# A change to a kernel

A Trainium2 kernel in raw Bass. Each change is traced through the code before it is run; then its result is given, and at the end why.

## The inputs

From the reference program:

~~~python
kernel_name = 'mk_macaron_d1_jaxref_r8_c8e35f'
_drawn_inputs = setup_inputs
def setup_inputs(seed: int=0):
    np.random.seed(seed)
    _w = jnp.asarray
    def _L0_attn_setup():
        import jax, jax.numpy as jnp
        import numpy as np
        DIM = 128
        def _circ_conv(x, key):
            D = x.shape[-1]
            return jnp.fft.irfft(jnp.fft.rfft(x, axis=-1) * jnp.fft.rfft(key), n=D, axis=-1)
        def _circ_corr(x, key):
            D = x.shape[-1]
            return jnp.fft.irfft(jnp.fft.rfft(x, axis=-1) * jnp.conj(jnp.fft.rfft(key)), n=D, axis=-1)
        key = jax.random.key(seed)
        k0, k1, k2 = jax.random.split(key, 3)
        B, T, D = (4, 256, DIM)
        x = jax.random.normal(k0, (B, T, D), dtype=jnp.float32)
        bind_key = jax.random.normal(k1, (D,), dtype=jnp.float32) * 0.02
        unbind_key = jax.random.normal(k2, (D,), dtype=jnp.float32) * 0.02
        gate = jnp.ones((1,), dtype=jnp.float32)
        decay = jnp.asarray(0.9, dtype=jnp.float32)
        return {'x': x, 'bind_key': bind_key, 'unbind_key': unbind_key, 'gate': gate, 'decay': decay}
    _L0_attn_in = _L0_attn_setup()
    def _L0_ffn_setup():
        import jax, jax.numpy as jnp
        import numpy as np
        B, T, C, H, E = (1, 32, 128, 256, 8)
        STD = 0.02
        key = jax.random.key(seed)
        ks = jax.random.split(key, 8)
        f32 = jnp.float32
        return {'x': jax.random.normal(ks[0], (B, T, C), f32), 'up': jax.random.normal(ks[1], (E, H, C), f32) * STD, 'gate': jax.random.normal(ks[2], (E, H, C), f32) * STD, 'down': jax.random.normal(ks[3], (E, C, H), f32) * STD, 'router': jax.random.normal(ks[4], (E, C), f32) * STD, 'w_up_s': jax.random.normal(ks[5], (H, C), f32) * STD, 'w_gate_s': jax.random.normal(ks[6], (H, C), f32) * STD, 'w_down_s': jax.random.normal(ks[7], (C, H), f32) * STD}
    _L0_ffn_in = _L0_ffn_setup()
    _d = {'L0_attn_x': _L0_attn_in['x'], 'L0_attn_bind_key': _L0_attn_in['bind_key'], 'L0_attn_unbind_key': _L0_attn_in['unbind_key'], 'L0_attn_gate': _L0_attn_in['gate'], 'L0_attn_decay': _L0_attn_in['decay'], 'L0_ffn_up': _L0_ffn_in['up'], 'L0_ffn_gate': _L0_ffn_in['gate'], 'L0_ffn_down': _L0_ffn_in['down'], 'L0_ffn_router': _L0_ffn_in['router'], 'L0_ffn_w_up_s': _L0_ffn_in['w_up_s'], 'L0_ffn_w_gate_s': _L0_ffn_in['w_gate_s'], 'L0_ffn_w_down_s': _L0_ffn_in['w_down_s']}
    _x0 = _d['L0_attn_x']
    _d['L0_attn_x'] = jax.random.normal(jax.random.fold_in(jax.random.key(seed), 1), (16, 256, 128), dtype=_x0.dtype)
    del _x0
    return _d
def setup_inputs(seed=0):
    import zlib
    import numpy as np
    out = dict(_drawn_inputs(seed))
    spreads = {}
    factors = {'L0_ffn_up': 8.0,
     'L0_ffn_gate': 8.0,
     'L0_ffn_down': 8.0,
     'L0_ffn_router': 8.0,
     'L0_ffn_w_up_s': 8.0,
     'L0_ffn_w_gate_s': 8.0,
     'L0_ffn_w_down_s': 8.0}
    for name, (base, spread) in spreads.items():
        noise = np.random.default_rng([zlib.crc32(name.encode()), seed]).standard_normal(out[name].shape)
        drawn = base * np.exp(spread * noise) if base else spread * noise
        out[name] = jnp.asarray(drawn.astype(out[name].dtype))
    for name, factor in factors.items():
        out[name] = (out[name] * factor).astype(out[name].dtype)
    return out
~~~

## The kernel

This version passes the check below. Parts that the changes do not touch are left out, as marked.

~~~python
from contextlib import ExitStack
import concourse.bass as bass
from concourse import mybir
ALU = mybir.AluOpType
ACT = mybir.ActivationFunctionType
AX = mybir.AxisListType
F32 = mybir.dt.float32
BF16 = mybir.dt.bfloat16
I32 = mybir.dt.int32
P = 128
C = 128
E = 8
SHARED = E
H = 256
HH = H // P
B, T = 16, 256
N = B * T
NT = N // P
TPG = 4
G = NT // TPG
GC = TPG * P
ROW = C + 4
CAP = N + P
X_LOADS = ((0, 1), (1, 2), (2, 4), (4, G))
NB = NT + E - 1
NBL = NB + 1
PADS_SP = 5
WR = 4
FETCH = 3
BU = 8
PAIRS = BU // 2
DUMP = N + E * P
EPS = 1e-05
LOADS = NBL // BU
ROUTE_STEPS = 7
RSTD_STEPS = 4
TAB_STEPS = 15
N_CONST = 10
N_TABLE_CONST = 6 + BU
def slot_blocks(s):
    return len(range(s, NB, BU))
def ahead(j, s):
    return not isinstance(j, int) or j * BU + s + 3 < NBL
def with_blocks(eng, step):
    for s in range(BU):
        step(0, s)
    with eng.Fori(1, NB // BU) as j:
        for s in range(BU):
            step(j, s)
    for b in range(NB // BU * BU, NB):
        step(b // BU, b % BU, more=b + 1 < NB)
def build(nc, x_in, gu_in, dn_in, router_in, bind_in, unbind_in, gate_in, decay_in, out):
    x_dram = x_in.rearrange("b t c -> (b t) c").rearrange("(i p) c -> p i c", p=P)
    out_dram = out.rearrange("b t c -> (b t) c").rearrange("(i p) c -> p i c", p=P)
    dispatched = nc.dram_tensor("dispatched", [E * CAP, ROW], F32, kind="Internal")
    returned = nc.dram_tensor("returned", [DUMP * (E + 1), C], F32, kind="Internal")
    returned_tiles = returned[0:N, :].rearrange("(i p) c -> p i c", p=P)
    with ExitStack() as ctx:
        def sb(name, shape, dt=F32):
            return ctx.enter_context(nc.sbuf_tensor(name, shape, dt))
        def sem(name):
            return ctx.enter_context(nc.semaphore(name))
        gu = sb("gu", [P, E + 1, 2 * H])
        dn = sb("dn", [P, E + 1, HH, C])
        routerT = sb("routerT", [P, E])
        ident = sb("ident", [P, P])
        before = sb("before", [P, P], BF16)
# ... lines 68 to 80 left out
        mix = sb("mix", [P, C])
        gate = sb("gate", [P, 1])
        decay = sb("decay", [P, 2])
        keep = sb("keep", [P, GC])
        xres = sb("xres", [P, NT, C])
        xn = sb("xn", [P, NT, ROW])
        xa = sb("xa", [P, 2 * TPG, C])
        back = sb("back", [P, NT, C])
        xnT = sb("xnT", [P, 2, GC])
        scanned = sb("scanned", [P, 2, GC])
        st = {k: sb("st_" + k, [P, TPG, 6]) for k in "fa"}
        mv = {k: sb("mv_" + k, [P, NT, 2]) for k in "fa"}
        var = {k: sb("var_" + k, [P, TPG]) for k in "fa"}
        mr = {k: sb("mr_" + k, [P, TPG]) for k in "fa"}
        scale = {k: sb("scale_" + k, [P, NT]) for k in "fa"}
# ... lines 96 to 131 left out
        bank = [ctx.enter_context(nc.psum_tensor(f"bank{i}", [P, GC], F32)) for i in range(8)]
        tp = {"f": bank[0], "a": bank[1]}
        rt = bank[2]
        o_ps = bank[3]
        g_ps, u_ps = [bank[4], bank[6]], [bank[5], bank[7]]
        LOG, RANK, TOT = slice(0, 32), slice(32, 64), slice(64, 64 + E)
# ... lines 138 to 149 left out
        xnT_ready = sem("xnT_ready")
# ... lines 151 to 155 left out
        gu_done = sem("gu_done")
        silu_done, mult_done = sem("silu_done"), sem("mult_done")
        down_done, half_done = sem("down_done"), sem("half_done")
# ... lines 159 to 161 left out
        x1_done, scan_done, mixed = sem("x1_done"), sem("scan_done"), sem("mixed")
        selfed, x2_done = sem("selfed"), sem("x2_done")
# ... lines 164 to 168 left out
        blk_gu, blk_silu, blk_mul = sem("blk_gu"), sem("blk_silu"), sem("blk_mul")
        blk_dn, blk_y = sem("blk_dn"), sem("blk_y")
        x3_done, stored = sem("x3_done"), sem("stored")
        block = ctx.enter_context(nc.Block())
        def tiles(buf, k):
            return buf[:, k * TPG:(k + 1) * TPG, :]
        def cols(buf, k):
            return buf[:, k * TPG:(k + 1) * TPG]
        def tile(buf, i):
            return buf[:, bass.ds(i, 1), :].rearrange("p a c -> p (a c)")
        def by_tile(ap):
            return ap.rearrange("p (t e) -> p t e", t=TPG)
        def valid(k):
            return 0 <= k < G
        def is_int(j):
            return isinstance(j, int)
        def steps(body, lag, ahead):
            for k in range(-ahead, G + lag):
                body(k)
        def expert_of(digits, b):
            return digits >> 3 * ((b - FETCH) % BU) & E - 1
        def load_digits(eng, i):
            return eng.value_load(tab_exp[0:1, bass.ds(i, 1)], min_val=0, max_val=E ** BU - 1)
        def send_pads(eng, experts):
            for e in experts:
                row = eng.value_load(pad_row[0:1, e:e + 1], min_val=0, max_val=E * CAP - P)
                eng.dma_start(dispatched[bass.ds(row, P), :], pads[:, e, :]).then_inc(pad_sent, 16)
        def stand(eng):
            eng.nop(nofuse=True)
        def wait_pos(eng, s, value):
            if not (isinstance(value, int) and value <= 0):
                eng.wait_ge(s, value)
        @block.sync
        def _(sp):
            def load_x(i):
                lo, hi = X_LOADS[i]
                sp.dma_start(xres[:, lo * TPG:hi * TPG, :], x_dram[:, lo * TPG:hi * TPG, :]).then_inc(x_in[i], 16)
            load_x(0)
            load_x(1)
            sp.dma_start(routerT[:], router_in).then_inc(small_in, 16)
            sp.dma_start(gu[:, SHARED, :], gu_in[:, SHARED, :]).then_inc(shared_in, 16)
            sp.dma_start(dn[:, SHARED, :, :], dn_in[:, SHARED, :, :]).then_inc(shared_in, 16)
            load_x(2)
            for key, hank in ((bind_in, hank_b), (unbind_in, hank_u)):
# ... lines 213 to 216 left out
            load_x(3)
            sp.dma_start(gu[:, 0:E, :], gu_in[:, 0:E, :]).then_inc(experts_in, 16)
            sp.dma_start(dn[:, 0:E, :, :], dn_in[:, 0:E, :, :]).then_inc(experts_in, 16)
            def block_row(b):
                return sp.value_load(tab_row[0:1, bass.ds(b, 1)], min_val=0, max_val=E * CAP - P)
            def load_block(f, j, s, row=None):
                b = j * BU + s
                wait_pos(sp, blk_turn, f * (NBL // 2) + (j - 1) * PAIRS + s // 2 + 1)
                stand(sp)
                first_use = isinstance(j, int) and j == 0
                wait_pos(sp, blk_tok, f * NB if first_use else f * NB + b - BU + 1)
                stand(sp)
                if row is None:
                    row = block_row(b)
                sp.dma_start(xs[:, s, :], dispatched[bass.ds(row, P), :]).then_inc(blk_in[s], 16)
            sp.wait_ge(table_const, N_TABLE_CONST)
            for f in range(2):
# ... lines 234 to 246 left out
                for k in range(G):
                    sp.dma_start(tiles(back, k), returned_tiles[:, k * TPG:(k + 1) * TPG, :]).then_inc(back_in[k], 16)
            sp.wait_ge(stored, 16 * G)
        @block.gpsimd
        def _(pool):
            chained = [0]
            small = dict(allow_small_or_imprecise_dtypes=True)
            def chain(ins):
                chained[0] += 1
                ins.then_inc(const_chain, 1)
                pool.wait_ge(const_chain, chained[0])
# ... lines 258 to 280 left out
            def scatter(f, k):
                pool.wait_ge(slotted, f * G + k + 1)
                for i in range(k * TPG, (k + 1) * TPG):
                    nc.gpsimd.indirect_dma_start(
                        dispatched[:, :], bass.IndirectOffsetOnAxis(slot[:, i:i + 1], 0),
                        xn[:, i, :], None, bounds_check=last_row).then_inc(sent, 16)
            def first_ffn(k):
                if valid(k + 2):
                    rstd("f", k + 2, k + 2)
                if valid(k):
                    scatter(0, k)
            def middle(k):
                if valid(k + 4):
                    rstd("a", k + 4, k + 4)
                if valid(k + 2):
                    rstd("f", G + k + 2, k + 2)
                if valid(k):
                    scatter(1, k)
            def experts(f):
                def tokens(j, s):
                    pool.wait_ge(blk_in[s], (f * LOADS + j + 1) * 16)
                    wait_pos(pool, blk_out[s], (f * slot_blocks(s) + j) * 16)
                    nc.gpsimd.tensor_tensor(token[:, s:s + 1], xs[:, s, C:C + 1].bitcast(I32),
                                            to_replica[:, bass.ds(j * BU + s, 1)], ALU.add).then_inc(blk_tok, 1)
                def send(j, s):
                    pool.wait_ge(blk_tok, f * NB + j * BU + s + 1)
                    pool.wait_ge(blk_y, f * NB + j * BU + s + 1)
                    stand(pool)
                    nc.gpsimd.indirect_dma_start(
                        returned[:, :], bass.IndirectOffsetOnAxis(token[:, s:s + 1], 0),
                        ey[:, s, :], None, bounds_check=last_back).then_inc(blk_out[s], 16)
                def step(j, s, more=True):
                    if more:
                        tokens(j + (s + 1) // BU, (s + 1) % BU)
                    send(j, s)
                pool.wait_ge(table_ready, f + 1)
                tokens(0, 0)
                with_blocks(pool, step)
# ... lines 319 to 339 left out
            chain(nc.gpsimd.memset(pads[:], 0.0))
            nc.gpsimd.iota(pads[:, :, C:C + 1].bitcast(I32), [[P, E], [0, 1]], base=N, channel_multiplier=1,
                           **small).then_inc(table_const, 1)
            for k in range(1, G):
                first_ffn(k)
            experts(0)
            steps(middle, 0, 4)
            experts(1)
        @block.scalar
        def _(act):
            def norm(kind, n, k, dst, at):
                act.wait_ge(rstd_done[kind], (n + 1) * RSTD_STEPS)
                for t in range(TPG):
                    i = k * TPG + t
                    last = nc.scalar.activation(dst[:, at * TPG + t, 0:C], xres[:, i, :], ACT.Identity,
                                                bias=shift[kind][:, i:i + 1], scale=scale[kind][:, i:i + 1])
                last.then_inc(normed[kind], 1)
            def add_self(k):
                act.wait_ge(normed["a"], k + 1)
                for i in range(k * TPG, (k + 1) * TPG):
                    last = nc.scalar.activation(xres[:, i, :], xres[:, i, :], ACT.Identity,
                                                bias=shift["a"][:, i:i + 1], scale=scale_more[:, i:i + 1])
                last.then_inc(selfed, 1)
            def evac_rows(n):
                act.wait_ge(turned["f"], n + 1)
                wait_pos(act, gu_done, (n - 1) * HH)
                nc.scalar.activation(xnT[:, n % 2, :], tp["f"][:], ACT.Copy).then_inc(xnT_ready, 1)
            def silu_half(n, h):
                act.wait_ge(gu_done, n * HH + h + 1)
                wait_pos(act, mult_done, (n - 1) * HH + h + 1)
                nc.scalar.activation(sg[:, h, :], g_ps[h][:], ACT.Silu).then_inc(silu_done, 1)
            def front(f, k):
                n = f * G + k
                if valid(k):
                    evac_rows(n)
                if f == 1 and valid(k + 2):
                    add_self(k + 2)
                if valid(k + 1):
                    norm("f", n + 1, k + 1, xn, k + 1)
                if valid(k - 1):
                    silu_half(n - 1, 0)
                if f == 1 and valid(k + 3):
                    wait_pos(act, turned["a"], k + 2)
                    norm("a", k + 3, k + 3, xa, (k + 3) % 2)
                if valid(k - 1):
                    silu_half(n - 1, 1)
                if k == G - 1:
                    act.wait_ge(pads_at, f + 1)
                    send_pads(act, range(PADS_SP, E))
            def experts(f):
                def evac_pair(j, pair):
                    act.wait_ge(blk_turn, f * LOADS * PAIRS + j * PAIRS + pair + 1)
                    n = j * BU + pair * 2 - 2
                    wait_pos(act, blk_gu, f * NB if isinstance(n, int) and n < 2 else f * NB + n)
                    nc.scalar.activation(xsT[:, pair % 2, :, :],
                                         bank[pair % 2][:, 0:2 * P].rearrange("p (s c) -> p s c", s=2),
                                         ACT.Copy).then_inc(blk_xT, 1)
                def silu(b, r):
                    act.wait_ge(blk_gu, f * NB + b + 1)
                    wait_pos(act, blk_mul, f * NB + b - WR + 1)
                    nc.scalar.activation(eg[:, r, :], bank[4 + r][:, 0:H], ACT.Silu).then_inc(blk_silu, 1)
                def copy_up(b, r, e):
                    wait_pos(act, blk_gu, f * NB + b - WR + 1)
                    stand(act)
                    nc.scalar.activation(wgu[:, r, :], tile(gu, e), ACT.Copy).then_inc(blk_wgu, 1)
                def step(j, s, more=True):
                    b = j * BU + s
                    if s == 0:
                        digits[0] = load_digits(act, j + 1)
                    if more:
                        silu(b + 1, (s + 1) % WR)
                    if is_int(j) and b == 0:
                        evac_pair(0, 1)
                    if not is_int(j) or b + FETCH < NB:
                        copy_up(b + FETCH, (s + FETCH) % WR, expert_of(digits[0], s + FETCH))
                    if s % 2 and ahead(j, s):
                        evac_pair(j + (s + 3) // BU, (s + 3) % BU // 2)
                wait_pos(act, blk_gu, f * NB)
                act.wait_ge(experts_in, 16 * 2)
                act.wait_ge(table_ready, f + 1)
                digits = [load_digits(act, 0)]
                for b in range(FETCH):
                    copy_up(b, b, expert_of(digits[0], b))
                evac_pair(0, 0)
                silu(0, 0)
                with_blocks(act, step)
            def first_ffn(k):
                front(0, k)
                if k == 0:
                    act.wait_ge(small_in, 16 * 5)
                    nc.scalar.activation(decay[:, 1:2], decay[:, 0:1], ACT.Tanh, scale=0.5).then_inc(tanh_done, 1)
            steps(first_ffn, 1, 1)
            experts(0)
            steps(lambda k: front(1, k), 1, 3)
            experts(1)
            for k in range(G):
                act.wait_ge(x3_done, k + 1)
                act.dma_start(out_dram[:, k * TPG:(k + 1) * TPG, :], tiles(xres, k)).then_inc(stored, 16)
        @block.vector
        def _(dve):
            def stats_of(kind, n, k):
                wait_pos(dve, stats[kind], n)
                for t in range(TPG):
                    moments(kind, k, t)
                aggregate(kind, n, k)
            def moments(kind, k, t):
                nc.vector.bn_stats(st[kind][:, t, :], xres[:, k * TPG + t, :]).then_inc(bn_done[kind], 1)
            def aggregate(kind, n, k):
                dve.wait_ge(bn_done[kind], (n + 1) * TPG)
                for t in range(TPG):
                    last = nc.vector.bn_aggr(mv[kind][:, k * TPG + t, :], st[kind][:, t, :])
                last.then_inc(stats[kind], 1)
            def add_half(k, what, done):
                nc.vector.scalar_tensor_tensor(out=tiles(xres, k), in0=what, scalar=0.5, in1=tiles(xres, k),
                                               op0=ALU.mult, op1=ALU.add).then_inc(done, 1)
            def add_back(f, k, done):
                dve.wait_ge(back_in[k], 16 * (f + 1))
                add_half(k, tiles(back, k), done)
            def scan(k):
                dve.wait_ge(turned["a"], k + 1)
                wait_pos(dve, mixed, k - 1)
                nc.vector.tensor_tensor_scan(scanned[:, k % 2, :], keep[:], tp["a"][:], 0.0, ALU.mult,
                                             ALU.add).then_inc(scan_done, 1)
            def add_retrieved(k):
                dve.wait_ge(mixed, k + 1)
                dve.wait_ge(selfed, k + 1)
                nc.vector.tensor_tensor(tiles(xres, k), by_tile(o_ps[:]), tiles(xres, k), ALU.add).then_inc(x2_done, 1)
                dve.wait_ge(x2_done, k + 1)
            def mult(n, h):
                dve.wait_ge(silu_done, n * HH + h + 1)
                wait_pos(dve, down_done, n - 1)
                nc.vector.tensor_tensor(hs[:, n % 2, h, :], sg[:, h, :], u_ps[h][:], ALU.mult).then_inc(mult_done, 1)
            def add_shared(n, k):
                dve.wait_ge(down_done, n + 1)
                add_half(k, by_tile(o_ps[:]), half_done)
            def choose(n, q, kind, m, k):
                step = [0]
                def link(ins):
                    step[0] += 1
                    ins.then_inc(route, 1)
                    if valid(k) and step[0] <= TPG:
                        moments(kind, k, step[0] - 1)
                    dve.wait_ge(route, n * ROUTE_STEPS + step[0])
                lg, pr, one = by_tile(rt[:, LOG]), by_tile(prefer[:]), chosen[:, q, 0:TPG, :]
                dve.wait_ge(logits, n + 1)
                wait_pos(dve, route, n * ROUTE_STEPS)
                if valid(k):
                    wait_pos(dve, stats[kind], m)
                link(nc.vector.tensor_reduce(top[:], lg, AX.X, ALU.max))
                link(nc.vector.tensor_tensor(cand[:], lg, top[:].unsqueeze(2).to_broadcast([P, TPG, E]), ALU.is_ge))
                link(nc.vector.tensor_tensor(cand[:], cand[:], pr, ALU.mult))
                link(nc.vector.tensor_reduce(first[:], cand[:], AX.X, ALU.max))
                link(nc.vector.tensor_tensor(one, pr, first[:].unsqueeze(2).to_broadcast([P, TPG, E]), ALU.is_equal))
                with nc.allow_low_precision("whole numbers up to NT"):
                    nc.vector.tensor_reduce(chosen[:, 1 - q, TPG, :], chosen[:, q, :, :].rearrange("p t e -> p e t"),
                                            AX.X, ALU.add).then_inc(route, 1)
                if valid(k):
                    aggregate(kind, m, k)
            def place_rows(n, k, q):
                dve.wait_ge(ranked, n + 1)
                wait_pos(dve, slotted, n)
                nc.vector.tensor_tensor(place[:], by_tile(rt[:, RANK]), chosen[:, q, 0:TPG, :],
                                        ALU.mult).then_inc(route, 1)
                if valid(k - 1):
                    mult(n - 1, 1)
                dve.wait_ge(route, (n + 1) * ROUTE_STEPS)
                with nc.allow_low_precision("whole numbers"):
                    nc.vector.tensor_reduce(cols(slot, k), place[:], AX.X, ALU.add).then_inc(slotted, 1)
            def front(f, k):
                n, q = f * G + k, k % 2
                kind, later = ("f", k + 2) if f == 0 else ("a", k + 4)
                if f == 0 and valid(later):
                    load = [i for i, (lo, hi) in enumerate(X_LOADS) if lo <= later < hi][0]
                    dve.wait_ge(x_in[load], 16)
                if valid(k):
                    choose(n, q, kind, later, later)
                elif valid(later):
                    stats_of(kind, later, later)
                if k == G:
                    tables()
                if valid(k - 1):
                    mult(n - 1, 0)
                if f == 1 and valid(k + 2):
                    add_retrieved(k + 2)
                    stats_of("f", n + 2, k + 2)
                if valid(k):
                    place_rows(n, k, q)
                elif valid(k - 1):
                    mult(n - 1, 1)
                if k == G - 1:
                    pads_behind(f)
                if k == G + 1:
                    first_weights(f)
                if valid(k - 2):
                    add_shared(n - 2, k - 2)
                if k == G - 1:
                    block_experts()
            def middle(k):
                if valid(k + 2):
                    scan(k + 2)
                if valid(k + 4):
                    add_back(0, k + 4, x1_done)
                    dve.wait_ge(x1_done, k + 5)
                front(1, k)
            def pads_behind(f):
                dve.wait_ge(totals, f + 1)
                if f == 0:
                    dve.wait_ge(table_const, N_TABLE_CONST)
                wait_pos(dve, table_ready, f)
                nc.vector.tensor_tensor(pad_row[:], rt[:, TOT], pad_base[:], ALU.add).then_inc(pads_at, 1)
            tab_steps = [0]
            def link(ins):
                tab_steps[0] += 1
                ins.then_inc(tabs, 1)
                dve.wait_ge(tabs, tab_steps[0])
            def block_experts():
                tot = rt[:, TOT]
                link(nc.vector.tensor_scalar(n_up[:], tot, float(P - 1), None, ALU.add))
                link(nc.vector.tensor_scalar(n_blk[:], n_up[:], P.bit_length() - 1, None, ALU.logical_shift_right))
                link(nc.vector.tensor_copy(blk[:], n_blk[:]))
                link(nc.vector.tensor_tensor(blk_upto[:], upto[:], blk[:].unsqueeze(1).to_broadcast([P, E, E]),
                                             ALU.mult))
                link(nc.vector.tensor_reduce(blk_end[:], blk_upto[:], AX.X, ALU.add))
                link(nc.vector.tensor_scalar(last_blk[:], blk_end[:, E - 1:E], -1.0, None, ALU.add))
                link(nc.vector.tensor_scalar(real_blk[:], block_no[:], last_blk[:], None, ALU.min))
                link(nc.vector.tensor_tensor(past[:], real_blk[:].unsqueeze(2).to_broadcast([P, NBL, E]),
                                             blk_end[:].unsqueeze(1).to_broadcast([P, NBL, E]), ALU.is_ge))
                link(nc.vector.tensor_reduce(blk_exp[:, BU - FETCH:BU - FETCH + NBL], past[:], AX.X, ALU.add))
                link(nc.vector.tensor_scalar(unused[:], blk[:], float(-P), float(CAP), ALU.mult, ALU.add))
            def tables():
                link(nc.vector.tensor_tensor(past_n[:], past[:], unused[:].unsqueeze(1).to_broadcast([P, NBL, E]),
                                             ALU.mult))
                link(nc.vector.tensor_reduce(blk_from[:], past_n[:], AX.X, ALU.add))
                link(nc.vector.scalar_tensor_tensor(out=to_replica[:], in0=real_blk[:], scalar=float(-DUMP),
                                                    in1=block_dump[:], op0=ALU.mult, op1=ALU.add))
                link(nc.vector.tensor_tensor(packed[:], blk_exp[:].rearrange("p (j s) -> p j s", s=BU),
                                             digit[:].unsqueeze(1).to_broadcast([P, LOADS + 1, BU]), ALU.mult))
                with nc.allow_low_precision("whole numbers below 2 ** 24"):
                    link(nc.vector.tensor_reduce(tab_exp[:], packed[:], AX.X, ALU.add))
                nc.vector.scalar_tensor_tensor(out=tab_row[:], in0=real_blk[:], scalar=float(P), in1=blk_from[:],
                                               op0=ALU.mult, op1=ALU.add).then_inc(table_ready, 1)
            def copy_down(f, b, r, e):
                wait_pos(dve, blk_dn, f * NB + b - WR + 1)
                stand(dve)
                nc.vector.tensor_copy(wdn[:, r, :], tile(dn[:].rearrange("p e h c -> p e (h c)"),
                                                         e)).then_inc(blk_wdn, 1)
            def first_weights(f):
                wait_pos(dve, blk_dn, f * NB)
                dve.wait_ge(experts_in, 16 * 2)
                dve.wait_ge(table_ready, f + 1)
                digits = load_digits(dve, 0)
                for b in range(FETCH):
                    copy_down(f, b, b, expert_of(digits, b))
            def experts(f):
                def mul(b, r):
                    dve.wait_ge(blk_silu, f * NB + b + 1)
                    wait_pos(dve, blk_dn, f * NB + b - WR + 1)
                    nc.vector.tensor_tensor(eh[:, r, :], eg[:, r, :], bank[4 + r][:, H:2 * H],
                                            ALU.mult).then_inc(blk_mul, 1)
                def evac_y(j, s):
                    dve.wait_ge(blk_dn, f * NB + j * BU + s + 1)
                    wait_pos(dve, blk_out[s], 16 * (f * slot_blocks(s) + j))
                    nc.vector.tensor_copy(ey[:, s, :], bank[2 + s % 2][:, 0:C]).then_inc(blk_y, 1)
                def step(j, s, more=True):
                    b = j * BU + s
                    if s == 0:
                        digits[0] = load_digits(dve, j + 1)
                    if more:
                        mul(b + 1, (s + 1) % WR)
                    if not is_int(j) or b > 1:
                        evac_y(j + (s - 2) // BU, (s - 2) % BU)
                    if not is_int(j) or b + FETCH < NB:
                        copy_down(f, b + FETCH, (s + FETCH) % WR, expert_of(digits[0], s + FETCH))
                digits = [None]
                mul(0, 0)
                with_blocks(dve, step)
                for b in range(NB - 2, NB):
                    evac_y(b // BU, b % BU)
            def prepare_attention():
                dve.wait_ge(mix_raw, 1)
                nc.vector.tensor_scalar(mix[:], tp["a"][:, 0:C], gate[:], None, ALU.mult).then_inc(setup, 1)
                dve.wait_ge(tanh_done, 1)
                nc.vector.tensor_scalar(decay[:, 0:1], decay[:, 1:2], 0.5, 0.5, ALU.mult, ALU.add).then_inc(setup, 1)
                nc.vector.memset(keep[:], 1.0).then_inc(setup, 1)
                dve.wait_ge(setup, 3)
                nc.vector.tensor_scalar(keep[:], keep[:], decay[:, 0:1], None, ALU.mult).then_inc(setup, 1)
                dve.wait_ge(setup, 4)
                nc.vector.memset(keep[:].rearrange("p (b t) -> p b t", t=T)[:, :, 0], 0.0).then_inc(setup, 1)
                dve.wait_ge(setup, 5)
            def first_ffn(k):
                front(0, k)
                if k == 0:
                    prepare_attention()
            steps(first_ffn, 2, 2)
            nc.vector.memset(chosen[:, 0, TPG, :], 0.0).then_inc(setup, 1)
            experts(0)
            steps(middle, 2, 4)
            experts(1)
            for k in range(G):
                add_back(1, k, x3_done)
        @block.tensor
        def _(pe):
            def turn(kind, n, src, at, free):
                pe.wait_ge(normed[kind], n + 1)
                wait_pos(pe, free, n)
                for t in range(TPG):
                    last = nc.tensor.transpose(tp[kind][:, t * P:(t + 1) * P], src[:, at * TPG + t, 0:C], ident[:])
                last.then_inc(turned[kind], 1)
            def gate_up(n, h):
                pe.wait_ge(xnT_ready, n + 1)
                wait_pos(pe, mult_done, (n - 1) * HH + h + 1)
                for ps, at in ((g_ps[h], h * P), (u_ps[h], H + h * P)):
                    last = nc.tensor.matmul(ps[:], gu[:, SHARED, at:at + P], xnT[:, n % 2, :], start=True, stop=True)
                last.then_inc(gu_done, 1)
            def down(n):
                pe.wait_ge(mult_done, (n + 1) * HH)
                for t in range(TPG):
                    for h in range(HH):
                        last = nc.tensor.matmul(o_ps[:, t * C:(t + 1) * C], hs[:, n % 2, h, t * P:(t + 1) * P],
                                                dn[:, SHARED, h, :], start=(h == 0), stop=(h == HH - 1))
                last.then_inc(down_done, 1)
            def front(f, k):
                n, q = f * G + k, k % 2
                if valid(k - 1):
                    gate_up(n - 1, 0)
                if valid(k):
                    pe.wait_ge(xnT_ready, n + 1)
                    wait_pos(pe, route, n * ROUTE_STEPS)
                    for t in range(TPG):
                        last = nc.tensor.matmul(rt[:, t * E:(t + 1) * E], xnT[:, q, t * P:(t + 1) * P], routerT[:],
                                                start=True, stop=True)
                    last.then_inc(logits, 1)
                if valid(k + 1):
                    turn("f", n + 1, xn, k + 1, xnT_ready)
                if f == 1 and valid(k + 2):
                    pe.wait_ge(scan_done, k + 3)
                    if valid(k - 3):
                        pe.wait_ge(half_done, n - 2)
                    for t in range(TPG):
                        last = nc.tensor.matmul(o_ps[:, t * C:(t + 1) * C], scanned[:, q, t * P:(t + 1) * P],
                                                mix[:], start=True, stop=True)
                    last.then_inc(mixed, 1)
                if valid(k - 1):
                    gate_up(n - 1, 1)
                if valid(k):
                    pe.wait_ge(route, n * ROUTE_STEPS + ROUTE_STEPS - 1)
                    if k == G - 1:
                        count_all()
                    ranks = by_tile(rt[:, RANK])
                    nc.tensor.matmul(ranks, before[:], chosen[:, q, 0:TPG, :], start=True, stop=False)
                    for t in range(TPG - 1):
                        nc.tensor.matmul(ranks[:, t + 1:TPG, :], ones[:],
                                         chosen[:, q, t:t + 1, :].to_broadcast([P, TPG - 1 - t, E]),
                                         start=False, stop=False)
                    nc.tensor.matmul(ranks, ones[:], chosen[:, q, TPG:TPG + 1, :].to_broadcast([P, TPG, E]),
                                     start=False, stop=False)
                    nc.tensor.matmul(ranks, ones[:], region[:].unsqueeze(1).to_broadcast([P, TPG, E]),
                                     start=False, stop=True).then_inc(ranked, 1)
                if valid(k - 2):
                    if f == 1 and valid(k + 2):
                        pe.wait_ge(x2_done, k + 3)
                    else:
                        wait_pos(pe, half_done, n - 2)
                    down(n - 2)
                if f == 1 and valid(k + 3):
                    turn("a", k + 3, xa, 1 - q, scan_done)
            def count_all():
                nc.tensor.matmul(rt[:, TOT], ones[:], chosen[:, G % 2, TPG, :], start=True,
                                 stop=True).then_inc(totals, 1)
            def experts(f):
                def turn_pair(j, pair):
                    n = f * LOADS * PAIRS + j * PAIRS + pair
                    wait_pos(pe, blk_xT, n - 1)
                    for s in (2 * pair, 2 * pair + 1):
                        pe.wait_ge(blk_in[s], (f * LOADS + j + 1) * 16)
                        last = nc.tensor.transpose(bank[pair % 2][:, s % 2 * P:(s % 2 + 1) * P], xs[:, s, 0:C],
                                                   ident[:])
                    last.then_inc(blk_turn, 1)
                def gate_up_block(j, s):
                    b = j * BU + s
                    pe.wait_ge(blk_xT, f * LOADS * PAIRS + j * PAIRS + s // 2 + 1)
                    pe.wait_ge(blk_wgu, f * NB + b + 1)
                    wait_pos(pe, blk_mul, f * NB + b - WR + 1)
                    for i in range(2 * HH):
                        last = nc.tensor.matmul(bank[4 + s % WR][:, i * P:(i + 1) * P],
                                                wgu[:, s % WR, i * P:(i + 1) * P], xsT[:, s // 2 % 2, s % 2, :],
                                                start=True, stop=True)
                    last.then_inc(blk_gu, 1)
                def down_block(b, s):
                    pe.wait_ge(blk_mul, f * NB + b + 1)
                    pe.wait_ge(blk_wdn, f * NB + b + 1)
                    wait_pos(pe, blk_y, f * NB + b - 1)
                    for h in range(HH):
                        last = nc.tensor.matmul(bank[2 + s % 2][:, 0:C], eh[:, s % WR, h * P:(h + 1) * P],
                                                wdn[:, s % WR, h * C:(h + 1) * C],
                                                start=(h == 0), stop=(h == HH - 1))
                    last.then_inc(blk_dn, 1)
                def step(j, s, more=True):
                    if more:
                        gate_up_block(j + (s + 1) // BU, (s + 1) % BU)
                    if is_int(j) and j * BU + s == 0:
                        turn_pair(0, 1)
                    else:
                        down_block(j * BU + s - 1, (s - 1) % BU)
                    if s % 2 and ahead(j, s):
                        turn_pair(j + (s + 3) // BU, (s + 3) % BU // 2)
                pe.wait_ge(table_ready, f + 1)
                turn_pair(0, 0)
                pe.wait_ge(half_done, (f + 1) * G)
                gate_up_block(0, 0)
                with_blocks(pe, step)
                down_block(NB - 1, (NB - 1) % BU)
            pe.wait_ge(const_made, N_CONST)
            pe.wait_ge(small_in, 16 * 5)
            nc.tensor.matmul(tp["a"][:, 0:C], hank_u[:], hank_b[:], start=True, stop=True).then_inc(mix_raw, 1)
            pe.wait_ge(shared_in, 16 * 2)
            steps(lambda k: front(0, k), 2, 1)
            pe.wait_ge(setup, 1)
            experts(0)
            pe.wait_ge(setup, 6)
            steps(lambda k: front(1, k), 2, 3)
            experts(1)
def kernel(L0_attn_x, L0_attn_bind_key, L0_attn_unbind_key, L0_attn_gate, L0_attn_decay, L0_ffn_up, L0_ffn_gate,
           L0_ffn_down, L0_ffn_router, L0_ffn_w_up_s, L0_ffn_w_gate_s, L0_ffn_w_down_s):
    import numpy as np
    import concourse.bacc as bacc
    from concourse.bass_utils import run_bass_kernel_spmd
    def a(x):
        return np.asarray(x)
    gates = np.concatenate([a(L0_ffn_gate), a(L0_ffn_w_gate_s)[None]], 0)
    ups = np.concatenate([a(L0_ffn_up), a(L0_ffn_w_up_s)[None]], 0)
    gu = np.concatenate([gates, ups], 1).transpose(2, 0, 1)
    downs = np.concatenate([a(L0_ffn_down), a(L0_ffn_w_down_s)[None]], 0)
    dn = downs.reshape(E + 1, C, HH, P).transpose(3, 0, 2, 1)
    arrays = {
        "x": a(L0_attn_x),
        "gu": gu,
        "dn": dn,
        "router": a(L0_ffn_router).T,
        "bind": np.concatenate([a(L0_attn_bind_key)] * 2),
        "unbind": np.concatenate([a(L0_attn_unbind_key)] * 2),
        "gate": a(L0_attn_gate).reshape(1),
        "decay": a(L0_attn_decay).reshape(1),
    }
    arrays = {name: np.ascontiguousarray(v) for name, v in arrays.items()}
    nc = bacc.Bacc("TRN2", target_bir_lowering=False, num_devices=1)
    ins = [nc.dram_tensor("in_" + name, v.shape, mybir.dt.from_np(v.dtype), kind="ExternalInput").ap()
           for name, v in arrays.items()]
    out = nc.dram_tensor("out", (B, T, C), F32, kind="ExternalOutput").ap()
    build(nc, *ins, out)
    r = run_bass_kernel_spmd(nc, [{"in_" + name: v for name, v in arrays.items()}], core_ids=[0])
    return r.results[0]["out"]
~~~

## The check

Each version is built for the chip and then run in the instruction-level simulator with its race detector on. The run must end, and the outputs must be finite and agree with the reference within bounds. A version can fail by a data race, a semaphore race, a deadlock, NaN or inf, wrong values, a read of memory that it has not written, or a refusal by the build. The simulator fills memory that was never written with NaN and refuses most reads of bytes that still belong to an earlier tile.

## Change 1, to the kernel above

~~~diff
--- before.py
+++ after.py
@@ -32,6 +32,9 @@
 DUMP = N + E * P
 EPS = 1e-05
 LOADS = NBL // BU
+PARTS = HH + 1
+PER_STEP = 2
+LATE = PARTS * (G - 1)
 ROUTE_STEPS = 7
 RSTD_STEPS = 4
 TAB_STEPS = 15
@@ -86,7 +89,7 @@
         xn = sb("xn", [P, NT, ROW])
         xa = sb("xa", [P, 2 * TPG, C])
         back = sb("back", [P, NT, C])
-        xnT = sb("xnT", [P, 2, GC])
+        xnT = sb("xnT", [P, G, GC])
         scanned = sb("scanned", [P, 2, GC])
         st = {k: sb("st_" + k, [P, TPG, 6]) for k in "fa"}
         mv = {k: sb("mv_" + k, [P, NT, 2]) for k in "fa"}
@@ -182,9 +185,13 @@
             return 0 <= k < G
         def is_int(j):
             return isinstance(j, int)
-        def steps(body, lag, ahead):
-            for k in range(-ahead, G + lag):
+        def steps(body, ahead):
+            for k in range(-ahead, G):
                 body(k)
+        def parts_at(k, i):
+            return [PER_STEP * (k - 1) + i] if 1 <= k < G else []
+        EARLY = range(PER_STEP * (G - 1), LATE)
+        LAST = range(LATE, PARTS * G)
         def expert_of(digits, b):
             return digits >> 3 * ((b - FETCH) % BU) & E - 1
         def load_digits(eng, i):
@@ -343,7 +350,7 @@
             for k in range(1, G):
                 first_ffn(k)
             experts(0)
-            steps(middle, 0, 4)
+            steps(middle, 4)
             experts(1)
         @block.scalar
         def _(act):
@@ -362,8 +369,12 @@
                 last.then_inc(selfed, 1)
             def evac_rows(n):
                 act.wait_ge(turned["f"], n + 1)
-                wait_pos(act, gu_done, (n - 1) * HH)
-                nc.scalar.activation(xnT[:, n % 2, :], tp["f"][:], ACT.Copy).then_inc(xnT_ready, 1)
+                wait_pos(act, gu_done, (n - G + 1) * HH)
+                nc.scalar.activation(xnT[:, n % G, :], tp["f"][:], ACT.Copy).then_inc(xnT_ready, 1)
+            def shared(f, j):
+                g, part = divmod(j, PARTS)
+                if part < HH:
+                    silu_half(f * G + g, part)
             def silu_half(n, h):
                 act.wait_ge(gu_done, n * HH + h + 1)
                 wait_pos(act, mult_done, (n - 1) * HH + h + 1)
@@ -376,13 +387,13 @@
                     add_self(k + 2)
                 if valid(k + 1):
                     norm("f", n + 1, k + 1, xn, k + 1)
-                if valid(k - 1):
-                    silu_half(n - 1, 0)
+                for j in parts_at(k, 0):
+                    shared(f, j)
                 if f == 1 and valid(k + 3):
                     wait_pos(act, turned["a"], k + 2)
                     norm("a", k + 3, k + 3, xa, (k + 3) % 2)
-                if valid(k - 1):
-                    silu_half(n - 1, 1)
+                for j in parts_at(k, 1):
+                    shared(f, j)
                 if k == G - 1:
                     act.wait_ge(pads_at, f + 1)
                     send_pads(act, range(PADS_SP, E))
@@ -428,10 +439,18 @@
                 if k == 0:
                     act.wait_ge(small_in, 16 * 5)
                     nc.scalar.activation(decay[:, 1:2], decay[:, 0:1], ACT.Tanh, scale=0.5).then_inc(tanh_done, 1)
-            steps(first_ffn, 1, 1)
+            steps(first_ffn, 1)
+            for j in EARLY:
+                shared(0, j)
             experts(0)
-            steps(lambda k: front(1, k), 1, 3)
+            for j in LAST:
+                shared(0, j)
+            steps(lambda k: front(1, k), 3)
+            for j in EARLY:
+                shared(1, j)
             experts(1)
+            for j in LAST:
+                shared(1, j)
             for k in range(G):
                 act.wait_ge(x3_done, k + 1)
                 act.dma_start(out_dram[:, k * TPG:(k + 1) * TPG, :], tiles(xres, k)).then_inc(stored, 16)
@@ -463,8 +482,15 @@
             def add_retrieved(k):
                 dve.wait_ge(mixed, k + 1)
                 dve.wait_ge(selfed, k + 1)
-                nc.vector.tensor_tensor(tiles(xres, k), by_tile(o_ps[:]), tiles(xres, k), ALU.add).then_inc(x2_done, 1)
+                nc.vector.tensor_tensor(tiles(xres, k), by_tile(tp["a"][:]), tiles(xres, k),
+                                        ALU.add).then_inc(x2_done, 1)
                 dve.wait_ge(x2_done, k + 1)
+            def shared(f, j):
+                g, part = divmod(j, PARTS)
+                if part < HH:
+                    mult(f * G + g, part)
+                else:
+                    add_shared(f * G + g, g)
             def mult(n, h):
                 dve.wait_ge(silu_done, n * HH + h + 1)
                 wait_pos(dve, down_done, n - 1)
@@ -500,8 +526,6 @@
                 wait_pos(dve, slotted, n)
                 nc.vector.tensor_tensor(place[:], by_tile(rt[:, RANK]), chosen[:, q, 0:TPG, :],
                                         ALU.mult).then_inc(route, 1)
-                if valid(k - 1):
-                    mult(n - 1, 1)
                 dve.wait_ge(route, (n + 1) * ROUTE_STEPS)
                 with nc.allow_low_precision("whole numbers"):
                     nc.vector.tensor_reduce(cols(slot, k), place[:], AX.X, ALU.add).then_inc(slotted, 1)
@@ -515,25 +539,24 @@
                     choose(n, q, kind, later, later)
                 elif valid(later):
                     stats_of(kind, later, later)
-                if k == G:
-                    tables()
-                if valid(k - 1):
-                    mult(n - 1, 0)
+                for j in parts_at(k, 0):
+                    shared(f, j)
                 if f == 1 and valid(k + 2):
                     add_retrieved(k + 2)
                     stats_of("f", n + 2, k + 2)
                 if valid(k):
                     place_rows(n, k, q)
-                elif valid(k - 1):
-                    mult(n - 1, 1)
                 if k == G - 1:
                     pads_behind(f)
-                if k == G + 1:
-                    first_weights(f)
-                if valid(k - 2):
-                    add_shared(n - 2, k - 2)
-                if k == G - 1:
-                    block_experts()
+                for j in parts_at(k, 1):
+                    shared(f, j)
+            def before_experts(f):
+                block_experts()
+                tables()
+                for j in EARLY:
+                    if j == EARLY[-1]:
+                        first_weights(f)
+                    shared(f, j)
             def middle(k):
                 if valid(k + 2):
                     scan(k + 2)
@@ -604,10 +627,10 @@
                     b = j * BU + s
                     if s == 0:
                         digits[0] = load_digits(dve, j + 1)
+                    if not is_int(j) or b > 1:
+                        evac_y(j + (s - 2) // BU, (s - 2) % BU)
                     if more:
                         mul(b + 1, (s + 1) % WR)
-                    if not is_int(j) or b > 1:
-                        evac_y(j + (s - 2) // BU, (s - 2) % BU)
                     if not is_int(j) or b + FETCH < NB:
                         copy_down(f, b + FETCH, (s + FETCH) % WR, expert_of(digits[0], s + FETCH))
                 digits = [None]
@@ -630,11 +653,17 @@
                 front(0, k)
                 if k == 0:
                     prepare_attention()
-            steps(first_ffn, 2, 2)
+            steps(first_ffn, 2)
+            before_experts(0)
             nc.vector.memset(chosen[:, 0, TPG, :], 0.0).then_inc(setup, 1)
             experts(0)
-            steps(middle, 2, 4)
+            for j in LAST:
+                shared(0, j)
+            steps(middle, 4)
+            before_experts(1)
             experts(1)
+            for j in LAST:
+                shared(1, j)
             for k in range(G):
                 add_back(1, k, x3_done)
         @block.tensor
@@ -645,14 +674,22 @@
                 for t in range(TPG):
                     last = nc.tensor.transpose(tp[kind][:, t * P:(t + 1) * P], src[:, at * TPG + t, 0:C], ident[:])
                 last.then_inc(turned[kind], 1)
-            def gate_up(n, h):
+            def shared(f, j):
+                g, part = divmod(j, PARTS)
+                n = f * G + g
+                if part < HH:
+                    gate_up(n, g, part)
+                else:
+                    down(n)
+            def gate_up(n, g, h):
                 pe.wait_ge(xnT_ready, n + 1)
                 wait_pos(pe, mult_done, (n - 1) * HH + h + 1)
                 for ps, at in ((g_ps[h], h * P), (u_ps[h], H + h * P)):
-                    last = nc.tensor.matmul(ps[:], gu[:, SHARED, at:at + P], xnT[:, n % 2, :], start=True, stop=True)
+                    last = nc.tensor.matmul(ps[:], gu[:, SHARED, at:at + P], xnT[:, g, :], start=True, stop=True)
                 last.then_inc(gu_done, 1)
             def down(n):
                 pe.wait_ge(mult_done, (n + 1) * HH)
+                wait_pos(pe, half_done, n)
                 for t in range(TPG):
                     for h in range(HH):
                         last = nc.tensor.matmul(o_ps[:, t * C:(t + 1) * C], hs[:, n % 2, h, t * P:(t + 1) * P],
@@ -660,27 +697,25 @@
                 last.then_inc(down_done, 1)
             def front(f, k):
                 n, q = f * G + k, k % 2
-                if valid(k - 1):
-                    gate_up(n - 1, 0)
+                for j in parts_at(k, 0):
+                    shared(f, j)
                 if valid(k):
                     pe.wait_ge(xnT_ready, n + 1)
                     wait_pos(pe, route, n * ROUTE_STEPS)
                     for t in range(TPG):
-                        last = nc.tensor.matmul(rt[:, t * E:(t + 1) * E], xnT[:, q, t * P:(t + 1) * P], routerT[:],
+                        last = nc.tensor.matmul(rt[:, t * E:(t + 1) * E], xnT[:, k, t * P:(t + 1) * P], routerT[:],
                                                 start=True, stop=True)
                     last.then_inc(logits, 1)
+                if f == 1 and valid(k + 2):
+                    pe.wait_ge(scan_done, k + 3)
+                    for t in range(TPG):
+                        last = nc.tensor.matmul(tp["a"][:, t * C:(t + 1) * C], scanned[:, q, t * P:(t + 1) * P],
+                                                mix[:], start=True, stop=True)
+                    last.then_inc(mixed, 1)
+                for j in parts_at(k, 1):
+                    shared(f, j)
                 if valid(k + 1):
                     turn("f", n + 1, xn, k + 1, xnT_ready)
-                if f == 1 and valid(k + 2):
-                    pe.wait_ge(scan_done, k + 3)
-                    if valid(k - 3):
-                        pe.wait_ge(half_done, n - 2)
-                    for t in range(TPG):
-                        last = nc.tensor.matmul(o_ps[:, t * C:(t + 1) * C], scanned[:, q, t * P:(t + 1) * P],
-                                                mix[:], start=True, stop=True)
-                    last.then_inc(mixed, 1)
-                if valid(k - 1):
-                    gate_up(n - 1, 1)
                 if valid(k):
                     pe.wait_ge(route, n * ROUTE_STEPS + ROUTE_STEPS - 1)
                     if k == G - 1:
@@ -695,14 +730,8 @@
                                      start=False, stop=False)
                     nc.tensor.matmul(ranks, ones[:], region[:].unsqueeze(1).to_broadcast([P, TPG, E]),
                                      start=False, stop=True).then_inc(ranked, 1)
-                if valid(k - 2):
-                    if f == 1 and valid(k + 2):
-                        pe.wait_ge(x2_done, k + 3)
-                    else:
-                        wait_pos(pe, half_done, n - 2)
-                    down(n - 2)
                 if f == 1 and valid(k + 3):
-                    turn("a", k + 3, xa, 1 - q, scan_done)
+                    turn("a", k + 3, xa, 1 - q, x2_done)
             def count_all():
                 nc.tensor.matmul(rt[:, TOT], ones[:], chosen[:, G % 2, TPG, :], start=True,
                                  stop=True).then_inc(totals, 1)
@@ -745,20 +774,30 @@
                         turn_pair(j + (s + 3) // BU, (s + 3) % BU // 2)
                 pe.wait_ge(table_ready, f + 1)
                 turn_pair(0, 0)
-                pe.wait_ge(half_done, (f + 1) * G)
+                pe.wait_ge(half_done, f * G + LATE // PARTS)
                 gate_up_block(0, 0)
                 with_blocks(pe, step)
                 down_block(NB - 1, (NB - 1) % BU)
+                pe.wait_ge(blk_mul, (f + 1) * NB)
+                pe.wait_ge(blk_y, (f + 1) * NB)
             pe.wait_ge(const_made, N_CONST)
             pe.wait_ge(small_in, 16 * 5)
             nc.tensor.matmul(tp["a"][:, 0:C], hank_u[:], hank_b[:], start=True, stop=True).then_inc(mix_raw, 1)
             pe.wait_ge(shared_in, 16 * 2)
-            steps(lambda k: front(0, k), 2, 1)
+            steps(lambda k: front(0, k), 1)
+            for j in EARLY:
+                shared(0, j)
             pe.wait_ge(setup, 1)
             experts(0)
+            for j in LAST:
+                shared(0, j)
             pe.wait_ge(setup, 6)
-            steps(lambda k: front(1, k), 2, 3)
+            steps(lambda k: front(1, k), 3)
+            for j in EARLY:
+                shared(1, j)
             experts(1)
+            for j in LAST:
+                shared(1, j)
 def kernel(L0_attn_x, L0_attn_bind_key, L0_attn_unbind_key, L0_attn_gate, L0_attn_decay, L0_ffn_up, L0_ffn_gate,
            L0_ffn_down, L0_ffn_router, L0_ffn_w_up_s, L0_ffn_w_gate_s, L0_ffn_w_down_s):
     import numpy as np
~~~

### Trace

1. Hunks in order, with B=16, T=256: NT=32, G=8, GC=512, HH=2, NB=39, NBL=40, LOADS=5.
 - Constants: `PARTS`=3, `PER_STEP`=2, `LATE`=21.
 - `xnT` grows from 2 to G slots.
 - `steps` loses `lag`. `parts_at`, `EARLY`=14..20 and `LAST`=21..23 are new.
 - Pool: only the `steps` call changes.
 - ACT: `evac_rows` takes slot `n % G` and a new `gu_done` wait. `shared` replaces the `silu_half` calls, and `LAST` runs after `experts`.
 - DVE: `add_retrieved` reads `tp["a"]` (bank 1). `shared` and `before_experts` are added. `mult` leaves `place_rows`. `evac_y` moves before `mul`. `LAST` follows `experts`.
 - PE: `shared`; `down` waits on `half_done`; the mix product moves to bank 1; `turn("a")` is gated by `x2_done`; the wait before `gate_up_block(0, 0)` is lowered; waits on `blk_mul` and `blk_y` are added after the blocks.

2. Space. `xnT` goes from 4 KiB to 16 KiB per partition. The large printed tensors (`gu` 18 KiB, `dn` 9, `xres` 16, `xn` 16.5, `back` 16, `xnT` 16, `xa` and `scanned` 4 each) make about 100 KiB of about 208 usable. Some declarations are left out, so no exact total is formed; the growth is small against that gap.

3. Part schedule. k=1 gives j=0,1 (group 0, both halves). k=2 gives j=2,3 (down 0, group 1 half 0). k=3 gives j=4,5 (group 1 half 1, down 1). k=7 gives j=12,13 (group 4, both halves). EARLY is down 4, then all of groups 5 and 6. LAST is group 7. Every part appears once, on all three engines in the same order.

4. Are `xnT` slots overwritten early? `evac_rows(8)` waits `gu_done` >= 2, so group 0's gate-ups are complete; its router matmul was earlier on PE, and matmuls complete in program order. `evac_rows(15)` waits 16, which is reached only by group 7's LAST gate-ups. The slot is held correctly.

5. Can the f=0 pipeline deadlock? The tightest step is k=3: PE's `down(1)` waits `mult_done` >= 4. `mult(1, 1)` is DVE j=4, after `choose(3)`, which needs `logits` 4. PE issued those matmuls between j=4 and j=5. The silu is ACT's j=4, after `norm`, whose rstd depends on earlier steps (the `rstd` body is left out). `half_done` >= 1 comes from DVE j=2 at k=2. At k=7, ACT reaches the `pads_at` wait after j=13, while DVE's `pads_behind` precedes its own j=13. No cycle appears.

6. Bank 1 in f=1. At k=-3 group 0 is turned. At k=-2 `scan(0)` reads it; PE waits `scan_done` >= 1 and writes the mix product; `add_retrieved(0)` waits `mixed` >= 1; `turn("a", 1, ...)` waits `x2_done` >= 1. At k=1 the turn of group 4 waits `x2_done` >= 4. Each writer has its reader's wait. `scanned` slot k%2 is protected by `wait_pos(dve, mixed, k - 1)`. VectorE gets one PSUM input there, which is legal.

7. `hs`, `sg` and bank 3. `mult(n)` waits `down_done` >= n-1, so downs 0..n-2 are finished with slot n%2. `silu_half` waits for the previous group's `mult`. The new `wait_pos(pe, half_done, n)` keeps `down(n)` behind `add_shared(n-1)`.

8. Entering the blocks: `half_done` >= 8f+7 means group 6 is added, hence its mults and silus are complete, so banks 3..7 are free. Bank 2 is guarded by `table_ready`, which follows the reads of `rt[:, TOT]`. Bank 1 is also covered by it, since `add_retrieved(7)` precedes the tables. Bank 0's last reader is covered by `xnT_ready`.

9. Leaving the blocks: `blk_mul` >= 39(f+1) and `blk_y` >= 39(f+1) free banks 4..7 and 2..3 before group 7 writes banks 4/5, 6/7 and 3. Each silu read precedes its mul.

10. `evac_y` before `mul`. At step b, DVE waits for down b-2. PE issues it at step b-1, needing `mul(b-2)` from DVE step b-3 and `blk_y` for b-4. PE's `gate_up_block(b)` ahead of it needs mul b-4. The reorder adds no cycle.

11. `before_experts(0)`, then the memset of `chosen[:, 0, TPG, :]`: `count_all` read that slice, and `pads_behind` waited for `totals`. `first_weights` waits `table_ready`, so its digit load follows `tab_exp`. Both hold.

12. Which orderings did the old wait `pe.wait_ge(half_done, (f + 1) * G)` supply? It made every `add_shared` of the pass precede the blocks, and thereby precede any later `add_back` to the same `xres` group. Now it demands only 7 or 15. Groups 0..6 remain covered; group 7 needs its own chain.

13. Group 7, f=0. `add_shared(7, 7)` raises `half_done` to 8. PE's `down(8)` (j=2, k=2, f=1) waits `half_done` >= 8, and DVE's `add_shared(8, 0)` waits `down_done` >= 9. `add_back(0, 7)` comes at middle k=3. The chain exists before the read of `xres` group 7.

14. Group 7, f=1. The last part is j=23: `add_shared(15, 7)` writes `tiles(xres, 7)` and raises `half_done` to 16. There is no `down(16)`. Who waits for 16? In the printed code PE's largest values are 15, at the block entry and at `down(15)`. DVE next runs `add_back(1, 0)` to `add_back(1, 7)`, whose only wait is `dve.wait_ge(back_in[k], 16 * (f + 1))`.

15. Does `back_in[7]` >= 32 imply it? Those loads follow the returned rows of the blocks, which precede LAST on DVE and PE. SP's lines before the loads are partly left out; nothing printed ties them to `half_done`. So `add_back(1, 7)` reads and rewrites `xres` tiles 28..31 after an unawaited write of the same bytes by the same engine.

16. Does engine order suffice? The Trainium skill's VectorE page says the DRAIN does not make a same-engine read-after-write safe, though it also says one intervening op removed the stale read; seven `add_back` ops intervene here. On silicon the value would probably be right. The check, however, uses a race detector, and this kernel places a wait between every other dependent DVE pair, even distant ones: `wait_pos(dve, slotted, n)`, `wait_pos(dve, stats[kind], n)`, and `x1_done` and `x2_done` awaited by their own engine. Distance is not an ordering edge of semaphores, so the pair appears unordered.

17. Weighing. Banks, slots and deadlock candidates close with explicit waits. One pair stays open on every schedule: the write by `add_shared(15, 7)` against `add_back(1, 7)` on `xres` group 7. Values would likely be right, so a race report is the expected first failure. The doubt lies in the unseen SP lines and in whether the detector accepts in-order distance on VectorE. The forecast is a data race.

Verdict before the run: it fails with a data race (chance of passing: 22 in 100).

### Result

The version failed with a data race.

~~~text
RaceCondition: Single-core race (core 0)
READ(xres) without proper synchronization with prior op WRITE(xres) which is DVE instruction #666, but this READ is only synchronized with DVE instructions through #665.
Prior Instruction I-4990 : DVE TensorScalarPtr wait:S[down_done]>=16 out=[dt.float32@xres_set+3584:[[4096, 128], [1, 512]]] in=[dt.float32@bank3_set:[[512, 128], [1, 512]], 0.5, dt.float32@xres_set+3584:[[4096, 128], [1, 512]]] op0=AluOpType.mult reverse0=False op1=AluOpType.add reverse1=False apply_transpose=False is_tensor_scalar_addr=False is_scalar_tensor_tensor=True is_tensor_tensor_scan=False negate_second_output=False  update:S[half_done]++1
Current Instruction I-5006 : DVE TensorScalarPtr wait:S[back_in7]>=32 out=[dt.float32@xres_set+3584:[[4096, 128], [1, 512]]] in=[dt.float32@back_set+3584:[[4096, 128], [1, 512]], 0.5, dt.float32@xres_set+3584:[[4096, 128], [1, 512]]] op0=AluOpType.mult reverse0=False op1=AluOpType.add reverse1=False apply_transpose=False is_tensor_scalar_addr=False is_scalar_tensor_tensor=True is_tensor_tensor_scan=False negate_second_output=False  update:S[x3_done]++1
~~~

## Trying a fix

Steps 14 and 15 found this fault: DVE #666, updating `half_done`, is `add_shared(15, 7)`; the unsynchronized read waiting `back_in7` >= 32 is `add_back(1, 7)`. DVE must await `half_done` >= 16 after `LAST`; pass 0 already has the chain of step 13.

~~~diff
--- before.py
+++ after.py
@@ -665,4 +665,5 @@
             for j in LAST:
                 shared(1, j)
+            dve.wait_ge(half_done, 2 * G)
             for k in range(G):
                 add_back(1, k, x3_done)
~~~

`add_shared` runs 2 * G = 16 times and each run increments `half_done` once, so the wait is reachable and covers the last write of `xres` group 7. All 16 increments precede it on DVE, and their own waits need nothing later, so no deadlock is added. The output stores stay behind `x3_done`. The remaining risk is a second unordered pair that the first report hid, but the race came near the end of the kernel, which leaves little untested. Chance of passing: 92 in 100.

The patched version passed the check.

The run confirms the missing order, with no second fault reported; the patched version was not run on a chip. The patch cures the fault by a true completion wait. Standing before the loop, it also holds `add_back(1, 0)` to `add_back(1, 6)`, which do not touch group 7. A wait inside `add_back` for its own group's `half_done` value is another place.

## Why change 1 failed

A VectorE read needs the completion of the earlier VectorE write to be awaited, directly or through a chain of waits, or an explicit drain between them, distance notwithstanding; that is the check's rule. In the kernel before the change, `pe.wait_ge(half_done, (f + 1) * G)` held `gate_up_block(0, 0)`, and DVE's `mul(0, 0)` inherited that order through `blk_gu` and `blk_silu`. By the measurement that step 16 cites from the Trainium skill's VectorE page, likely only the checker objects here; not run on a chip.

The trace in hindsight. The forecast was right. Steps 12 to 15 decided it: the lowered `half_done` wait, the chain that survives for f=0 through `down(8)`, and its absence for f=1. The result settles step 16's doubt: the detector does not accept in-order distance on VectorE, even across seven `add_back` calls. It also bears on step 15's left-out SP lines, which brought DVE no knowledge of the last `add_shared`. Step 2 formed no complete space total and step 5 left the `rstd` body open; the patched version, which differs by one wait, shows that neither hid a failure of this check.

To carry over. When a wait is lowered so that the last group's work can move behind later work, list every later access to that group's buffer, same engine included, and find for each pass which semaphore value still covers the moved write; the last pass lacks the next pass's waits.
